# A change to a kernel

A Trainium2 kernel in Tile for eight cores. Each change is traced through the code before it is run; then its result is given, and at the end why.

## The kernel

This version passes the check below.

~~~python
import numpy as np
import ml_dtypes
import concourse.bass as bass
import concourse.tile as tile
from concourse import mybir
from concourse.libnrt import PhysicalAddress
from concourse.replica_groups import get_dma_mask_from_physical
from concourse.libnrt import logical_to_physical_core_id
F32 = mybir.dt.float32
BF16 = mybir.dt.bfloat16
ALU = mybir.AluOpType
ACTF = mybir.ActivationFunctionType
C_DECAY = 0.01 * 0.01
NH = 16
E = 8
def input_shard_spec():
    return {"L0_attn_x": (("core_a", "core_b"), None, None)}
def _tables():
    u = np.arange(256)
    c = C_DECAY
    pos = np.exp(c * u)
    neg = np.exp(-c * u)
    rows = np.concatenate([pos, neg])[None, :].astype(np.float32)
    scale = 1.0 / (np.sqrt(np.float32(128.0)) + 1e-8)
    p = np.arange(128)
    cst = np.zeros((128, 260), np.float32)
    for t in (0, 1):
        v = 128 * t + p
        f = pos if t == 0 else neg
        d = np.exp(-c * np.abs(v[:, None] - v[None, :]))
        cst[:, 128 * t:128 * t + 128] = d / (f[v][:, None] * f[v][None, :])
    for q in range(128):
        cst[q, 256 + (q % 32) // 8] = scale
    return rows, cst
def kernel(tc, ins, outs):
    nc = tc.nc
    out = outs[0]
    rows_np, cst_np = _tables()
    rows_d = nc.inline_tensor(rows_np)
    cst_d = nc.inline_tensor(cst_np)
    id_d = nc.inline_tensor(np.eye(128).astype(ml_dtypes.bfloat16))
    ET = mybir.EngineType
    with (
        tc.sbuf_pool(name="c", bufs=1) as cp,
        tc.sbuf_pool(name="w", bufs=2) as wp,
        tc.psum_pool(name="big", bufs=3) as pbig,
        tc.psum_pool(name="sm", bufs=2) as psm,
        tc.manual_schedule(engines={ET.PE, ET.DVE, ET.Activation, ET.Pool, ET.SP}),
    ):
        def S(shape, dt, name):
            return cp.tile(shape, dt, name=name)
        def PF(name):
            return psm.tile([128, 512], F32, name=name, tag="sm")
        def PB(name):
            return psm.tile([128, 512], BF16, name=name, tag="sm")
        V, A, G, T, Y = nc.vector, nc.scalar, nc.gpsimd, nc.tensor, nc.sync
        x_bf = S([128, 4, 128], BF16, "x_bf")
        dec = S([128, 512], F32, "dec")
        ident = S([128, 128], BF16, "ident")
        cst = S([128, 260], F32, "cst")
        diag = cst[:, 0:256]
        mask4 = cst[:, 256:260]
        wr = S([8, 128], BF16, "wr")
        W1T = [S([128, 1, 2048], BF16, "W1Ta"), S([128, 1, 2048], BF16, "W1Tb")]
        W2T = S([128, 4, 1024], BF16, "W2T")
        b1 = S([128, 128], BF16, "b1")
        wqkv = S([128, 4, 128], BF16, "wqkv")
        wd = S([128, 32], BF16, "wd")
        wu = S([32, 256], BF16, "wu")
        br = S([128, 8], BF16, "br")
        lnw = S([128, 128], BF16, "lnw")
        lnb = S([128, 128], BF16, "lnb")
        b2 = S([8, 128], BF16, "b2")
        zb = S([128, 512], BF16, "zb")
        ones = S([128, 128], BF16, "ones")
        mhalf = S([128, 4], F32, "mhalf")
        eps = S([128, 1], F32, "eps")
        junk = S([128, 1], F32, "junk")
        vA = S([128, 4, NH, 9], BF16, "vA")
        gat = [S([128, 8, 128], BF16, "gat0"), S([128, 8, 128], BF16, "gat1")]
        w1v = ins["L0_ffn_W1"].rearrange("e f h -> (e f) h")
        w2v = ins["L0_ffn_W2"].rearrange("e h f -> (e h) f")
        def row(nm, n):
            return ins[nm].rearrange("(o e) -> o e", o=1).to_broadcast([128, n])
        V.memset(eps[:], 1e-5)
        V.memset(zb[:], 0.0)
        Y.dma_start(out=x_bf[:], in_=ins["L0_attn_x"][0].rearrange("(a p) d -> p a d", p=128))
        Y.dma_start(out=W1T[0][:], in_=w1v[0:2048, :], transpose=True)
        A.dma_start(out=ident[:], in_=id_d[:, :])
        A.activation(junk[:], eps[:], ACTF.Sqrt)
        for g in range(4):
            G.dma_start(out=b1[32 * g:32 * g + 32, :], in_=ins["L0_ffn_b1"].rearrange("e (c f) -> (e c) f", f=128))
        G.dma_start(out=wr[:], in_=ins["L0_ffn_Wr"][:, :])
        for i in (1, 2):
            G.dma_start(out=wqkv[:, i, :], in_=ins["L0_attn_" + ("Wq", "Wk", "Wv")[i]][:, :])
        G.dma_start(out=wd[:], in_=ins["L0_attn_W_down_kv"][:, :])
        G.memset(ones[:], 1.0)
        G.memset(mhalf[:], -0.5)
        hv = V.snap(V.partition_id() % 2)
        ht = T.snap(T.partition_id() % 2)
        Y.dma_start(out=W1T[1][:], in_=w1v[2048:4096, :], transpose=True)
        Y.dma_start(out=W2T[:], in_=w2v[:, :], transpose=True)
        def own(hr, t):
            return x_bf[:, bass.ds(hr * 2 + t, 1), :]
        def oth(hr, t):
            return x_bf[:, bass.ds((1 - hr) * 2 + t, 1), :]
        wps = pbig.tile([128, 1024], F32, name="wps", tag="big")
        for i in range(6):
            T.matmul(wps[:, 0:512], zb[:, 0:128], zb[:], start=True, stop=True)
        st = S([128, 4, 6], F32, "st")
        mv = S([128, 4, 2], F32, "mv")
        ve = S([128, 4], F32, "ve")
        rstd = S([128, 4], F32, "rstd")
        xn = S([128, 4, 128], BF16, "xn")
        xnT = S([128, 512], BF16, "xnT")
        for t in range(2):
            V.bn_stats(st[:, t:t + 1, :], own(hv, t))
        for t in range(2):
            V.bn_aggr(mv[:, t, :], st[:, t, :])
        A.activation(ve[:, 0:2], mv[:, 0:2, 1], ACTF.Sqrt, bias=eps[:])
        V.reciprocal(rstd[:, 0:2], ve[:, 0:2])
        for t in range(2):
            V.tensor_scalar(xn[:, t:t + 1, :], own(hv, t), mv[:, t, 0:1], rstd[:, t:t + 1], ALU.subtract, ALU.mult)
        wrT = S([128, 8], BF16, "wrT")
        xT = S([128, 256], BF16, "xT")
        psx = PB("ps_x")
        T.transpose(psx[:, 256:264], wr[:], ident[0:8, 0:8])
        for t in range(2):
            T.transpose(psx[:, t * 128:(t + 1) * 128], own(ht, t), ident[:])
        gT = S([128, E, 4, 256], BF16, "gT")
        hps = {}
        def up_bias(e):
            for k in range(2):
                hps[e + k] = pbig.tile([128, 4, 256], F32, name="hp", tag="big")
                for m in range(2):
                    g = 32 * (2 * k + m)
                    r = g + (e + k) * 4 + 2 * m
                    T.matmul(hps[e + k][:, 2 * m:2 * m + 2, :], b1[g:g + 32, :], ident[g:g + 32, r:r + 2].unsqueeze(2).to_broadcast([32, 2, 256]), start=True, stop=False)
        def up_mm(e):
            for c in range(4):
                f0 = (e % 4) * 512 + c * 128
                T.matmul(hps[e][:, c, :], W1T[e // 4][:, 0, f0:f0 + 128], xnT[:, 0:256], start=False, stop=(c % 2 == 1))
        def gelu(e):
            A.activation(gT[:, e, :, :], hps[e][:], ACTF.Gelu)
        G.dma_start(out=wu[:, 0:128], in_=ins["L0_attn_W_up_k"][:, :])
        G.dma_start(out=wu[:, 128:256], in_=ins["L0_attn_W_up_v"][:, :])
        G.dma_start(out=br[:], in_=row("L0_ffn_br", 8))
        G.dma_start(out=wqkv[:, 0, :], in_=ins["L0_attn_Wq"][:, :])
        up_bias(0)
        psn = PB("ps_n")
        for t in range(2):
            T.transpose(psn[:, t * 128:(t + 1) * 128], xn[:, t, :], ident[:])
        V.tensor_copy(xnT[:, 0:256], psn[:, 0:256])
        up_mm(0)
        up_mm(1)
        gelu(0)
        gelu(1)
        V.tensor_copy(wrT[:], psx[:, 256:264])
        V.tensor_copy(xT[:], psx[:, 0:256])
        for t in range(2):
            V.bn_stats(st[:, 2 + t:3 + t, :], oth(hv, t))
        for t in range(2):
            V.bn_aggr(mv[:, 2 + t, :], st[:, 2 + t, :])
        V.tensor_scalar_add(ve[:, 2:4], mv[:, 2:4, 1], 1e-5)
        G.tensor_tensor(rstd[:, 2:4], ve[:, 2:4], mhalf[:, 0:2], ALU.pow)
        G.dma_start(out=dec[:], in_=rows_d[0:1, :].to_broadcast([128, 512]))
        G.dma_start(out=cst[:], in_=cst_d[:, :])
        G.memset(vA[:], 1.0)
        G.dma_start(out=b2[:], in_=ins["L0_ffn_b2"][:, :])
        G.dma_start(out=lnb[:], in_=row("L0_ffn_ln_b", 128))
        G.dma_start(out=lnw[:], in_=row("L0_ffn_ln_w", 128))
        G.dma_start(out=wqkv[:, 3, :], in_=ins["L0_attn_Wo"][:, :])
        hg = G.snap(G.partition_id() % 2)
        Sm = S([128, 8], F32, "Sm")
        lg = S([128, 2, 8], F32, "lg")
        lt = S([128, 2, 8], F32, "lt")
        mx = S([128, 2, 8], F32, "mx")
        dd = S([128, 2], F32, "dd")
        th = S([128, 2], F32, "th")
        w2 = S([128, 2], F32, "w2")
        cw = S([128, 8, 2], F32, "cw")
        cwb = S([128, 2, 8], BF16, "cwb")
        cwT = S([8, 256], BF16, "cwT")
        rps = PF("rps")
        T.matmul(rps[:, 0:8], ones[:], wrT[:], start=True, stop=True)
        for a in range(2):
            T.matmul(rps[:, 8 + a * 8:16 + a * 8], xT[:, a * 128:(a + 1) * 128], wrT[:], start=True, stop=True)
        sT = S([128, 128], BF16, "sT")
        aT = S([32, 128], BF16, "aT")
        mkv = S([128, 256], BF16, "mkv")
        pss = PF("ps_s")
        T.matmul(pss[:, 0:128], wqkv[:, 1, :], ident[:], start=True, stop=False)
        T.matmul(pss[:, 0:128], wqkv[:, 2, :], ident[:], start=False, stop=True)
        V.tensor_copy(Sm[:], rps[:, 0:8])
        V.tensor_copy(sT[:], pss[:, 0:128])
        for a in range(2):
            V.scalar_tensor_tensor(lt[:, a, :], Sm[:], mv[:, a, 0:1], rps[:, 8 + a * 8:16 + a * 8], ALU.mult, ALU.subtract, reverse1=True)
        up_bias(2)
        up_mm(2)
        psa = PF("ps_a")
        T.matmul(psa[0:32, 0:128], wd[:], sT[:], start=True, stop=True)
        V.tensor_copy(aT[:], psa[0:32, 0:128])
        for t in range(2):
            V.tensor_scalar(xn[:, 2 + t:3 + t, :], oth(hv, t), mv[:, 2 + t, 0:1], rstd[:, 2 + t:3 + t], ALU.subtract, ALU.mult)
        up_mm(3)
        gelu(2)
        gelu(3)
        psm_ = PF("ps_m")
        T.matmul(psm_[:, 0:256], aT[:], wu[:], start=True, stop=True)
        V.tensor_copy(mkv[:], psm_[:, 0:256])
        pst = PB("ps_t")
        for t in range(2):
            T.transpose(pst[:, t * 128:(t + 1) * 128], xn[:, 2 + t, :], ident[:])
        V.tensor_copy(xnT[:, 256:512], pst[:, 0:256])
        for a in range(2):
            V.scalar_tensor_tensor(lg[:, a, :], lt[:, a, :], rstd[:, a:a + 1], br[:], ALU.mult, ALU.add)
        for a in range(2):
            V.max(mx[:, a, :], lg[:, a, :])
        up_bias(4)
        up_mm(4)
        qsb = S([128, 2, 256], BF16, "qsb")
        qm = S([128, 2, 4, 256], BF16, "qm")
        qps = PF("qps")
        T.matmul(qps[:, 0:256], wqkv[:, 0, :], xnT[:, 0:256], start=True, stop=True)
        kT = S([128, 512], BF16, "kT")
        kps = PF("kps")
        T.matmul(kps[:], mkv[:, 0:128], xnT[:], start=True, stop=True)
        up_mm(5)
        gelu(4)
        gelu(5)
        dself = dec[:].rearrange("p (b u) -> p b u", b=4)[:, 0::3, :]
        V.tensor_tensor(qsb[:, 0, :].rearrange("p (b u) -> p b u", b=2), qps[:, 0:256].rearrange("p (b u) -> p b u", b=2), dself, ALU.mult)
        V.tensor_tensor(qsb[:, 1, :], qps[:, 0:256], dec[:, bass.ds(hv * 256, 256)], ALU.mult)
        V.tensor_tensor(kT[:, 0:256].rearrange("p (b u) -> p b u", b=2), kps[:, 0:256].rearrange("p (b u) -> p b u", b=2), dself, ALU.mult)
        V.scalar_tensor_tensor(kT[:, 256:512], kps[:, 256:512], float(np.exp(-C_DECAY * 256.0)), dec[:, bass.ds((1 - hv) * 256, 256)], ALU.mult, ALU.mult)
        V.tensor_sub(dd[:], mx[:, :, 0], mx[:, :, 1])
        vps = PF("vps")
        for t in range(4):
            T.matmul(vps[:, t * 128:(t + 1) * 128], xnT[:, t * 128:(t + 1) * 128], mkv[:, 128:256], start=True, stop=True)
        for j in range(4):
            V.tensor_scalar(qm[:, :, j, :], qsb[:], mask4[:, j:j + 1], None, ALU.mult)
        up_bias(6)
        up_mm(6)
        up_mm(7)
        gelu(6)
        A.activation(th[:], dd[:], ACTF.Tanh, scale=0.5)
        gelu(7)
        V.tensor_copy(vA[:, :, :, 0:8], vps[:].rearrange("p (t h d) -> p t h d", t=4, h=NH))
        V.tensor_scalar(w2[:], th[:], -0.5, 0.5, ALU.mult, ALU.add)
        for a in range(2):
            V.tensor_scalar(lt[:, a, :], lg[:, a, :], mx[:, a, 1:2], w2[:, a:a + 1], ALU.is_ge, ALU.mult)
            V.tensor_scalar(cw[:, :, a], lg[:, a, :], mx[:, a, 0:1], th[:, a:a + 1], ALU.is_ge, ALU.mult)
        V.tensor_add(cw[:], cw[:], lt[:].rearrange("p a e -> p e a"))
        V.tensor_copy(cwb[:], cw[:].rearrange("p e a -> p a e"))
        acc = S([128, 2, 128], F32, "acc")
        xnf = S([128, 2, 128], F32, "xnf")
        xlb = S([128, 2, 128], F32, "xlb")
        for a in range(2):
            G.tensor_scalar(xnf[:, a:a + 1, :], own(hg, a), mv[:, a, 0:1], rstd[:, a:a + 1], ALU.subtract, ALU.mult)
        for a in range(2):
            G.tensor_tensor(xlb[:, a:a + 1, :], own(hg, a), lnb[:].unsqueeze(1), ALU.add)
        for a in range(2):
            G.memset(gat[a][:], 0.0)
        base = S([128, 2, 128], F32, "base")
        fin = [S([128, 128], BF16, "fin0"), S([128, 128], BF16, "fin1")]
        oT = S([128, 2, 128], BF16, "oT")
        yps, tmps = {}, {}
        def moe_b2():
            psc = PB("ps_cw")
            for a in range(2):
                T.transpose(psc[0:8, a * 128:(a + 1) * 128], cwb[:, a, :], ident[:])
            V.tensor_copy(cwT[:], psc[0:8, 0:256])
            yp = PF("yb")
            for a in range(2):
                T.matmul(yp[:, a * 128:(a + 1) * 128], cwT[:, a * 128:(a + 1) * 128], b2[:], start=True, stop=True)
            V.tensor_add(acc[:], xnf[:], yp[:, 0:256].rearrange("p (a d) -> p a d", a=2))
        def moe_down(e):
            if e % 2 == 0:
                yps[e // 2] = psm.tile([128, 4, 128], F32, name="yp", tag="sm")
            yp = yps[e // 2]
            for a in range(2):
                for c in range(4):
                    T.matmul(yp[:, (e % 2) * 2 + a, :], gT[:, e, c, a * 128:(a + 1) * 128], W2T[:, c, e * 128:(e + 1) * 128], start=(c == 0), stop=(c == 3))
        def moe_add(k):
            tmp = wp.tile([128, 4, 128], F32, name="tmp", tag="tmp")
            V.tensor_tensor(tmp[:], yps[k][:], cw[:, 2 * k:2 * k + 2, :].rearrange("p e a -> p (e a)").unsqueeze(2).to_broadcast([128, 4, 128]), ALU.mult)
            for q in range(2):
                G.tensor_tensor(acc[:], acc[:], tmp[:, 2 * q:2 * q + 2, :], ALU.add)
        def moe_fin():
            st2 = S([128, 2, 6], F32, "st2")
            mv2 = S([128, 2, 2], F32, "mv2")
            ve2 = S([128, 2], F32, "ve2")
            rs2 = S([128, 2], F32, "rs2")
            for a in range(2):
                V.bn_stats(st2[:, a, :], acc[:, a, :])
            for a in range(2):
                V.bn_aggr(mv2[:, a, :], st2[:, a, :])
            V.tensor_scalar_add(ve2[:], mv2[:, :, 1], 1e-12)
            G.tensor_tensor(rs2[:], ve2[:], mhalf[:, 0:2], ALU.pow)
            V.scalar_tensor_tensor(base[:, 0, :], acc[:, 0, :], mv2[:, 0, 0:1], lnw[:], ALU.subtract, ALU.mult)
            V.scalar_tensor_tensor(base[:, 0, :], base[:, 0, :], rs2[:, 0:1], xlb[:, 0, :], ALU.mult, ALU.add)
            G.tensor_scalar(base[:, 1, :], acc[:, 1, :], mv2[:, 1, 0:1], rs2[:, 1:2], ALU.subtract, ALU.mult)
            G.tensor_tensor(base[:, 1, :], base[:, 1, :], lnw[:], ALU.mult)
            G.tensor_tensor(base[:, 1, :], base[:, 1, :], xlb[:, 1, :], ALU.add)
        tiles = []
        for a in range(2):
            n = [(a, 2, 0), (a, 2, 1), (a, 3, 0), (a, 3, 1), (a, 1 - a, 0), (a, 1 - a, 1)]
            d = [(a, a, 0), (a, a, 1)]
            tiles += [n[0], n[1], n[2], d[0], n[3], d[1], n[4], n[5]]
        NT = len(tiles)
        sps, exs, ops = {}, {}, {}
        def scores(i):
            a, kt, gp = tiles[i]
            var = 1 if kt >= 2 else 0
            sp = pbig.tile([128, 2, 4, 128], F32, name="sp", tag="big")
            sps[i] = sp
            for gg in range(2):
                g = gp * 2 + gg
                T.matmul(sp[:, gg, :, :], kT[32 * g:32 * g + 32, kt * 128:(kt + 1) * 128], qm[32 * g:32 * g + 32, var, :, a * 128:(a + 1) * 128], start=True, stop=True)
            if kt == a:
                V.tensor_tensor(sp[:].rearrange("p g j u -> p (g j) u"), sp[:].rearrange("p g j u -> p (g j) u"), diag[:, a * 128:(a + 1) * 128].unsqueeze(1).to_broadcast([128, 8, 128]), ALU.mult)
        def expo(i):
            ex = wp.tile([128, 8, 128], BF16, name="ex", tag="ex", bufs=4)
            exs[i] = ex
            A.activation(ex[:], sps[i][:].rearrange("p g j u -> p (g j) u"), ACTF.Exp)
        def av(i):
            a, kt, gp = tiles[i]
            if i % 8 == 0:
                ops[a] = PF("op")
            for hh in range(8):
                head = gp * 8 + hh
                T.matmul(ops[a][:, head * 9:head * 9 + 9], exs[i][:, hh, :], vA[:, kt, head, :], start=(i % 8 == 0 and hh == 0), stop=(i % 8 == 7 and hh == 7))
        rcs, ons = {}, {}
        def fin1(a):
            ov = ops[a][:, 0:144].rearrange("p (h d) -> p h d", d=9)
            rc = wp.tile([128, NH, 1], F32, name="rc", tag="rc")
            V.reciprocal(rc[:], ov[:, :, 8:9])
            on = wp.tile([128, NH, 8], BF16, name="on", tag="on")
            V.tensor_tensor(on[:], ov[:, :, 0:8], rc[:].to_broadcast([128, NH, 8]), ALU.mult)
            ons[a] = on
        def fin2(a):
            ps = PB("ps_ot")
            T.transpose(ps[:, 0:128], ons[a][:].rearrange("p h d -> p (h d)"), ident[:])
            V.tensor_copy(oT[:, a, :], ps[:, 0:128])
        def fin3(a):
            ps = PF("ps_f")
            T.matmul(ps[:, 0:128], oT[:, a, :], wqkv[:, 3, :], start=True, stop=True)
            V.tensor_add(fin[a][:], ps[:, 0:128], base[:, a, :])
        outv = out.rearrange("b s d -> (b s) d").rearrange("(r a p) d -> a p r d", r=8, p=128)
        def gather(cc, a):
            recv = cc.sems[a]
            for arm in tc.SwitchCoreId([ET.Pool]):
                rank = arm.logical % 8
                dst = arm.logical - rank
                me = arm.pa.phys
                dphys = logical_to_physical_core_id(dst, arm.node_id_4)
                dpa = PhysicalAddress.from_phys(dphys, node_id=arm.node_id_4)
                mask = get_dma_mask_from_physical(me, dphys)
                cc.remote_dma(gat[a][:, rank, :], fin[a][:], remote_sem=recv, pid=dpa.pnc, routing_id=dpa.rid, dma_engine_mask=mask)
                if rank == 0:
                    tot = 0
                    for r in range(8):
                        tot += bin(get_dma_mask_from_physical(logical_to_physical_core_id(dst + r, arm.node_id_4), dphys)).count("1")
                    cc.wait_inc(recv, tot, acquire=[gat[a][:]])
            Y.dma_start(out=outv[a], in_=gat[a][:])
        def warm(n):
            for _ in range(n):
                T.matmul(ops[1][:, 256:512], zb[:, 0:128], zb[:, 0:256], start=False, stop=False)
        with tc.collective(replica_groups=[list(range(8))], shared_outs=[gat[0][:], gat[1][:]], sems=2) as cc:
            extra = {
                0: [(moe_down, 2)],
                1: [(moe_down, 3), (moe_add, 1)],
                2: [(moe_down, 4)],
                3: [(moe_down, 5), (moe_add, 2)],
                4: [(moe_down, 6)],
                5: [(moe_down, 7), (moe_add, 3)],
                6: [(warm, 4), (fin2, 0)],
                7: [],
            }
            scores(0)
            scores(1)
            moe_b2()
            moe_down(0)
            moe_down(1)
            moe_add(0)
            expo(0)
            expo(1)
            for k in range(8):
                if k < 7:
                    scores(2 * k + 2)
                    scores(2 * k + 3)
                if k == 7:
                    fin3(0)
                    gather(cc, 0)
                av(2 * k)
                for f, arg in extra[k]:
                    f(arg)
                av(2 * k + 1)
                if k == 3:
                    fin1(0)
                if k == 5:
                    moe_fin()
                if k < 7:
                    expo(2 * k + 2)
                    expo(2 * k + 3)
            fin1(1)
            fin2(1)
            fin3(1)
            gather(cc, 1)
~~~

## The check

Each version is built for the chip and then run in the instruction-level simulator with its race detector on. The run must end, and the outputs must be finite and agree with the reference within bounds. A version can fail by a data race, a semaphore race, a deadlock, NaN or inf, wrong values, a read of memory that it has not written, or a refusal by the build. The simulator fills memory that was never written with NaN and refuses most reads of bytes that still belong to an earlier tile. Tile gives a tile its slot at its first write; tiles of one tag take their slots in the order in which the code first writes them, while other ready work may be reordered; a deadlock over slots is found when the kernel is built.

## Change 1, to the kernel above

~~~diff
--- before.py
+++ after.py
@@ -62,7 +62,7 @@
         mask4 = cst[:, 256:260]
         wr = S([8, 128], BF16, "wr")
         W1T = [S([128, 1, 2048], BF16, "W1Ta"), S([128, 1, 2048], BF16, "W1Tb")]
-        W2T = S([128, 4, 1024], BF16, "W2T")
+        W2T = [S([128, 4, 512], BF16, "W2Ta"), S([128, 4, 512], BF16, "W2Tb")]
         b1 = S([128, 128], BF16, "b1")
         wqkv = S([128, 4, 128], BF16, "wqkv")
         wd = S([128, 32], BF16, "wd")
@@ -88,25 +88,35 @@
         Y.dma_start(out=W1T[0][:], in_=w1v[0:2048, :], transpose=True)
         A.dma_start(out=ident[:], in_=id_d[:, :])
         A.activation(junk[:], eps[:], ACTF.Sqrt)
-        for g in range(4):
-            G.dma_start(out=b1[32 * g:32 * g + 32, :], in_=ins["L0_ffn_b1"].rearrange("e (c f) -> (e c) f", f=128))
+        b1v = ins["L0_ffn_b1"].rearrange("e (c f) -> (e c) f", f=128)
+        for g in range(2, 4):
+            A.dma_start(out=b1[32 * g:32 * g + 32, :], in_=b1v)
+        A.dma_start(out=wqkv[:, 1, :], in_=ins["L0_attn_Wk"][:, :])
+        A.dma_start(out=wqkv[:, 2, :], in_=ins["L0_attn_Wv"][:, :])
+        for g in range(2):
+            G.dma_start(out=b1[32 * g:32 * g + 32, :], in_=b1v)
         G.dma_start(out=wr[:], in_=ins["L0_ffn_Wr"][:, :])
-        for i in (1, 2):
-            G.dma_start(out=wqkv[:, i, :], in_=ins["L0_attn_" + ("Wq", "Wk", "Wv")[i]][:, :])
         G.dma_start(out=wd[:], in_=ins["L0_attn_W_down_kv"][:, :])
+        G.dma_start(out=wu[:, 0:128], in_=ins["L0_attn_W_up_k"][:, :])
+        G.dma_start(out=wu[:, 128:256], in_=ins["L0_attn_W_up_v"][:, :])
         G.memset(ones[:], 1.0)
         G.memset(mhalf[:], -0.5)
+        G.dma_start(out=br[:], in_=row("L0_ffn_br", 8))
+        G.dma_start(out=cst[:], in_=cst_d[:, :])
+        G.memset(vA[:], 1.0)
         hv = V.snap(V.partition_id() % 2)
-        ht = T.snap(T.partition_id() % 2)
+        Y.dma_start(out=dec[:], in_=rows_d[0:1, :].to_broadcast([128, 512]))
         Y.dma_start(out=W1T[1][:], in_=w1v[2048:4096, :], transpose=True)
-        Y.dma_start(out=W2T[:], in_=w2v[:, :], transpose=True)
+        Y.dma_start(out=W2T[0][:], in_=w2v[0:512, :], transpose=True)
+        Y.dma_start(out=W2T[1][:], in_=w2v[512:1024, :], transpose=True)
         def own(hr, t):
             return x_bf[:, bass.ds(hr * 2 + t, 1), :]
         def oth(hr, t):
             return x_bf[:, bass.ds((1 - hr) * 2 + t, 1), :]
         wps = pbig.tile([128, 1024], F32, name="wps", tag="big")
-        for i in range(6):
+        for i in range(9):
             T.matmul(wps[:, 0:512], zb[:, 0:128], zb[:], start=True, stop=True)
+        ht = T.snap(T.partition_id() % 2)
         st = S([128, 4, 6], F32, "st")
         mv = S([128, 4, 2], F32, "mv")
         ve = S([128, 4], F32, "ve")
@@ -118,59 +128,68 @@
         for t in range(2):
             V.bn_aggr(mv[:, t, :], st[:, t, :])
         A.activation(ve[:, 0:2], mv[:, 0:2, 1], ACTF.Sqrt, bias=eps[:])
+        A.dma_start(out=wqkv[:, 0, :], in_=ins["L0_attn_Wq"][:, :])
         V.reciprocal(rstd[:, 0:2], ve[:, 0:2])
         for t in range(2):
             V.tensor_scalar(xn[:, t:t + 1, :], own(hv, t), mv[:, t, 0:1], rstd[:, t:t + 1], ALU.subtract, ALU.mult)
-        wrT = S([128, 8], BF16, "wrT")
-        xT = S([128, 256], BF16, "xT")
-        psx = PB("ps_x")
-        T.transpose(psx[:, 256:264], wr[:], ident[0:8, 0:8])
-        for t in range(2):
-            T.transpose(psx[:, t * 128:(t + 1) * 128], own(ht, t), ident[:])
         gT = S([128, E, 4, 256], BF16, "gT")
         hps = {}
-        def up_bias(e):
+        def up_tile(e):
+            hps[e] = pbig.tile([128, 4, 256], F32, name="hp", tag="big")
+        def up_bias(e, first):
             for k in range(2):
-                hps[e + k] = pbig.tile([128, 4, 256], F32, name="hp", tag="big")
                 for m in range(2):
                     g = 32 * (2 * k + m)
                     r = g + (e + k) * 4 + 2 * m
-                    T.matmul(hps[e + k][:, 2 * m:2 * m + 2, :], b1[g:g + 32, :], ident[g:g + 32, r:r + 2].unsqueeze(2).to_broadcast([32, 2, 256]), start=True, stop=False)
-        def up_mm(e):
+                    st_ = first or k == 1
+                    T.matmul(hps[e + k][:, 2 * m:2 * m + 2, :], b1[g:g + 32, :], ident[g:g + 32, r:r + 2].unsqueeze(2).to_broadcast([32, 2, 256]), start=st_, stop=not st_)
+        def up_mm(e, first):
             for c in range(4):
                 f0 = (e % 4) * 512 + c * 128
-                T.matmul(hps[e][:, c, :], W1T[e // 4][:, 0, f0:f0 + 128], xnT[:, 0:256], start=False, stop=(c % 2 == 1))
+                T.matmul(hps[e][:, c, :], W1T[e // 4][:, 0, f0:f0 + 128], xnT[:, 0:256], start=(first and c % 2 == 0), stop=(not first and c % 2 == 1))
         def gelu(e):
             A.activation(gT[:, e, :, :], hps[e][:], ACTF.Gelu)
-        G.dma_start(out=wu[:, 0:128], in_=ins["L0_attn_W_up_k"][:, :])
-        G.dma_start(out=wu[:, 128:256], in_=ins["L0_attn_W_up_v"][:, :])
-        G.dma_start(out=br[:], in_=row("L0_ffn_br", 8))
-        G.dma_start(out=wqkv[:, 0, :], in_=ins["L0_attn_Wq"][:, :])
-        up_bias(0)
+        up_tile(0)
+        up_tile(1)
+        up_bias(0, True)
         psn = PB("ps_n")
         for t in range(2):
             T.transpose(psn[:, t * 128:(t + 1) * 128], xn[:, t, :], ident[:])
         V.tensor_copy(xnT[:, 0:256], psn[:, 0:256])
-        up_mm(0)
-        up_mm(1)
+        up_mm(0, False)
+        up_mm(1, False)
         gelu(0)
         gelu(1)
-        V.tensor_copy(wrT[:], psx[:, 256:264])
-        V.tensor_copy(xT[:], psx[:, 0:256])
         for t in range(2):
             V.bn_stats(st[:, 2 + t:3 + t, :], oth(hv, t))
         for t in range(2):
             V.bn_aggr(mv[:, 2 + t, :], st[:, 2 + t, :])
         V.tensor_scalar_add(ve[:, 2:4], mv[:, 2:4, 1], 1e-5)
         G.tensor_tensor(rstd[:, 2:4], ve[:, 2:4], mhalf[:, 0:2], ALU.pow)
-        G.dma_start(out=dec[:], in_=rows_d[0:1, :].to_broadcast([128, 512]))
-        G.dma_start(out=cst[:], in_=cst_d[:, :])
-        G.memset(vA[:], 1.0)
         G.dma_start(out=b2[:], in_=ins["L0_ffn_b2"][:, :])
         G.dma_start(out=lnb[:], in_=row("L0_ffn_ln_b", 128))
         G.dma_start(out=lnw[:], in_=row("L0_ffn_ln_w", 128))
         G.dma_start(out=wqkv[:, 3, :], in_=ins["L0_attn_Wo"][:, :])
         hg = G.snap(G.partition_id() % 2)
+        wrT = S([128, 8], BF16, "wrT")
+        xT = S([128, 256], BF16, "xT")
+        psx = PB("ps_x")
+        T.transpose(psx[:, 256:264], wr[:], ident[0:8, 0:8])
+        for t in range(2):
+            T.transpose(psx[:, t * 128:(t + 1) * 128], own(ht, t), ident[:])
+        sT = S([128, 128], BF16, "sT")
+        aT = S([32, 128], BF16, "aT")
+        mkv = S([128, 256], BF16, "mkv")
+        pss = PF("ps_s")
+        T.matmul(pss[:, 0:128], wqkv[:, 1, :], ident[:], start=True, stop=False)
+        T.matmul(pss[:, 0:128], wqkv[:, 2, :], ident[:], start=False, stop=True)
+        V.tensor_copy(wrT[:], psx[:, 256:264])
+        V.tensor_copy(xT[:], psx[:, 0:256])
+        V.tensor_copy(sT[:], pss[:, 0:128])
+        up_tile(2)
+        up_mm(2, True)
+        for t in range(2):
+            V.tensor_scalar(xn[:, 2 + t:3 + t, :], oth(hv, t), mv[:, 2 + t, 0:1], rstd[:, 2 + t:3 + t], ALU.subtract, ALU.mult)
         Sm = S([128, 8], F32, "Sm")
         lg = S([128, 2, 8], F32, "lg")
         lt = S([128, 2, 8], F32, "lt")
@@ -181,43 +200,23 @@
         cw = S([128, 8, 2], F32, "cw")
         cwb = S([128, 2, 8], BF16, "cwb")
         cwT = S([8, 256], BF16, "cwT")
-        rps = PF("rps")
-        T.matmul(rps[:, 0:8], ones[:], wrT[:], start=True, stop=True)
-        for a in range(2):
-            T.matmul(rps[:, 8 + a * 8:16 + a * 8], xT[:, a * 128:(a + 1) * 128], wrT[:], start=True, stop=True)
-        sT = S([128, 128], BF16, "sT")
-        aT = S([32, 128], BF16, "aT")
-        mkv = S([128, 256], BF16, "mkv")
-        pss = PF("ps_s")
-        T.matmul(pss[:, 0:128], wqkv[:, 1, :], ident[:], start=True, stop=False)
-        T.matmul(pss[:, 0:128], wqkv[:, 2, :], ident[:], start=False, stop=True)
-        V.tensor_copy(Sm[:], rps[:, 0:8])
-        V.tensor_copy(sT[:], pss[:, 0:128])
-        for a in range(2):
-            V.scalar_tensor_tensor(lt[:, a, :], Sm[:], mv[:, a, 0:1], rps[:, 8 + a * 8:16 + a * 8], ALU.mult, ALU.subtract, reverse1=True)
-        up_bias(2)
-        up_mm(2)
+        up_tile(3)
+        up_bias(2, False)
         psa = PF("ps_a")
         T.matmul(psa[0:32, 0:128], wd[:], sT[:], start=True, stop=True)
         V.tensor_copy(aT[:], psa[0:32, 0:128])
-        for t in range(2):
-            V.tensor_scalar(xn[:, 2 + t:3 + t, :], oth(hv, t), mv[:, 2 + t, 0:1], rstd[:, 2 + t:3 + t], ALU.subtract, ALU.mult)
-        up_mm(3)
         gelu(2)
+        up_mm(3, False)
         gelu(3)
+        pst = PB("ps_t")
+        for t in range(2):
+            T.transpose(pst[:, t * 128:(t + 1) * 128], xn[:, 2 + t, :], ident[:])
+        V.tensor_copy(xnT[:, 256:512], pst[:, 0:256])
         psm_ = PF("ps_m")
         T.matmul(psm_[:, 0:256], aT[:], wu[:], start=True, stop=True)
         V.tensor_copy(mkv[:], psm_[:, 0:256])
-        pst = PB("ps_t")
-        for t in range(2):
-            T.transpose(pst[:, t * 128:(t + 1) * 128], xn[:, 2 + t, :], ident[:])
-        V.tensor_copy(xnT[:, 256:512], pst[:, 0:256])
-        for a in range(2):
-            V.scalar_tensor_tensor(lg[:, a, :], lt[:, a, :], rstd[:, a:a + 1], br[:], ALU.mult, ALU.add)
-        for a in range(2):
-            V.max(mx[:, a, :], lg[:, a, :])
-        up_bias(4)
-        up_mm(4)
+        up_tile(4)
+        up_mm(4, True)
         qsb = S([128, 2, 256], BF16, "qsb")
         qm = S([128, 2, 4, 256], BF16, "qm")
         qps = PF("qps")
@@ -225,33 +224,48 @@
         kT = S([128, 512], BF16, "kT")
         kps = PF("kps")
         T.matmul(kps[:], mkv[:, 0:128], xnT[:], start=True, stop=True)
-        up_mm(5)
-        gelu(4)
-        gelu(5)
         dself = dec[:].rearrange("p (b u) -> p b u", b=4)[:, 0::3, :]
         V.tensor_tensor(qsb[:, 0, :].rearrange("p (b u) -> p b u", b=2), qps[:, 0:256].rearrange("p (b u) -> p b u", b=2), dself, ALU.mult)
         V.tensor_tensor(qsb[:, 1, :], qps[:, 0:256], dec[:, bass.ds(hv * 256, 256)], ALU.mult)
         V.tensor_tensor(kT[:, 0:256].rearrange("p (b u) -> p b u", b=2), kps[:, 0:256].rearrange("p (b u) -> p b u", b=2), dself, ALU.mult)
         V.scalar_tensor_tensor(kT[:, 256:512], kps[:, 256:512], float(np.exp(-C_DECAY * 256.0)), dec[:, bass.ds((1 - hv) * 256, 256)], ALU.mult, ALU.mult)
+        up_tile(5)
+        up_bias(4, False)
+        gelu(4)
+        up_mm(5, False)
+        gelu(5)
+        rps = PF("rps")
+        T.matmul(rps[:, 0:8], ones[:], wrT[:], start=True, stop=True)
+        for a in range(2):
+            T.matmul(rps[:, 8 + a * 8:16 + a * 8], xT[:, a * 128:(a + 1) * 128], wrT[:], start=True, stop=True)
+        V.tensor_copy(Sm[:], rps[:, 0:8])
+        for a in range(2):
+            V.scalar_tensor_tensor(lt[:, a, :], Sm[:], mv[:, a, 0:1], rps[:, 8 + a * 8:16 + a * 8], ALU.mult, ALU.subtract, reverse1=True)
+        up_tile(6)
+        up_mm(6, True)
+        for j in range(4):
+            V.tensor_scalar(qm[:, :, j, :], qsb[:], mask4[:, j:j + 1], None, ALU.mult)
+        for a in range(2):
+            V.scalar_tensor_tensor(lg[:, a, :], lt[:, a, :], rstd[:, a:a + 1], br[:], ALU.mult, ALU.add)
+        for a in range(2):
+            V.max(mx[:, a, :], lg[:, a, :])
         V.tensor_sub(dd[:], mx[:, :, 0], mx[:, :, 1])
         vps = PF("vps")
         for t in range(4):
             T.matmul(vps[:, t * 128:(t + 1) * 128], xnT[:, t * 128:(t + 1) * 128], mkv[:, 128:256], start=True, stop=True)
-        for j in range(4):
-            V.tensor_scalar(qm[:, :, j, :], qsb[:], mask4[:, j:j + 1], None, ALU.mult)
-        up_bias(6)
-        up_mm(6)
-        up_mm(7)
+        up_tile(7)
+        up_bias(6, False)
         gelu(6)
+        up_mm(7, False)
         A.activation(th[:], dd[:], ACTF.Tanh, scale=0.5)
         gelu(7)
-        V.tensor_copy(vA[:, :, :, 0:8], vps[:].rearrange("p (t h d) -> p t h d", t=4, h=NH))
         V.tensor_scalar(w2[:], th[:], -0.5, 0.5, ALU.mult, ALU.add)
         for a in range(2):
             V.tensor_scalar(lt[:, a, :], lg[:, a, :], mx[:, a, 1:2], w2[:, a:a + 1], ALU.is_ge, ALU.mult)
             V.tensor_scalar(cw[:, :, a], lg[:, a, :], mx[:, a, 0:1], th[:, a:a + 1], ALU.is_ge, ALU.mult)
         V.tensor_add(cw[:], cw[:], lt[:].rearrange("p a e -> p e a"))
         V.tensor_copy(cwb[:], cw[:].rearrange("p e a -> p a e"))
+        V.tensor_copy(vA[:, :, :, 0:8], vps[:].rearrange("p (t h d) -> p t h d", t=4, h=NH))
         acc = S([128, 2, 128], F32, "acc")
         xnf = S([128, 2, 128], F32, "xnf")
         xlb = S([128, 2, 128], F32, "xlb")
@@ -273,19 +287,19 @@
             yp = PF("yb")
             for a in range(2):
                 T.matmul(yp[:, a * 128:(a + 1) * 128], cwT[:, a * 128:(a + 1) * 128], b2[:], start=True, stop=True)
-            V.tensor_add(acc[:], xnf[:], yp[:, 0:256].rearrange("p (a d) -> p a d", a=2))
+            V.tensor_add(acc[:], acc[:], yp[:, 0:256].rearrange("p (a d) -> p a d", a=2))
         def moe_down(e):
             if e % 2 == 0:
                 yps[e // 2] = psm.tile([128, 4, 128], F32, name="yp", tag="sm")
             yp = yps[e // 2]
             for a in range(2):
                 for c in range(4):
-                    T.matmul(yp[:, (e % 2) * 2 + a, :], gT[:, e, c, a * 128:(a + 1) * 128], W2T[:, c, e * 128:(e + 1) * 128], start=(c == 0), stop=(c == 3))
-        def moe_add(k):
+                    T.matmul(yp[:, (e % 2) * 2 + a, :], gT[:, e, c, a * 128:(a + 1) * 128], W2T[e // 4][:, c, (e % 4) * 128:(e % 4 + 1) * 128], start=(c == 0), stop=(c == 3))
+        def moe_add(k, first=False):
             tmp = wp.tile([128, 4, 128], F32, name="tmp", tag="tmp")
             V.tensor_tensor(tmp[:], yps[k][:], cw[:, 2 * k:2 * k + 2, :].rearrange("p e a -> p (e a)").unsqueeze(2).to_broadcast([128, 4, 128]), ALU.mult)
             for q in range(2):
-                G.tensor_tensor(acc[:], acc[:], tmp[:, 2 * q:2 * q + 2, :], ALU.add)
+                G.tensor_tensor(acc[:], xnf[:] if first and q == 0 else acc[:], tmp[:, 2 * q:2 * q + 2, :], ALU.add)
         def moe_fin():
             st2 = S([128, 2, 6], F32, "st2")
             mv2 = S([128, 2, 2], F32, "mv2")
@@ -306,7 +320,7 @@
         for a in range(2):
             n = [(a, 2, 0), (a, 2, 1), (a, 3, 0), (a, 3, 1), (a, 1 - a, 0), (a, 1 - a, 1)]
             d = [(a, a, 0), (a, a, 1)]
-            tiles += [n[0], n[1], n[2], d[0], n[3], d[1], n[4], n[5]]
+            tiles += [n[0], n[1], n[2], n[3], d[0], n[4], d[1], n[5]]
         NT = len(tiles)
         sps, exs, ops = {}, {}, {}
         def scores(i):
@@ -367,42 +381,50 @@
             for _ in range(n):
                 T.matmul(ops[1][:, 256:512], zb[:, 0:128], zb[:, 0:256], start=False, stop=False)
         with tc.collective(replica_groups=[list(range(8))], shared_outs=[gat[0][:], gat[1][:]], sems=2) as cc:
-            extra = {
-                0: [(moe_down, 2)],
-                1: [(moe_down, 3), (moe_add, 1)],
-                2: [(moe_down, 4)],
-                3: [(moe_down, 5), (moe_add, 2)],
-                4: [(moe_down, 6)],
-                5: [(moe_down, 7), (moe_add, 3)],
-                6: [(warm, 4), (fin2, 0)],
-                7: [],
-            }
             scores(0)
+            moe_down(0)
             scores(1)
-            moe_b2()
-            moe_down(0)
             moe_down(1)
-            moe_add(0)
+            scores(2)
+            moe_add(0, True)
+            moe_down(2)
+            moe_down(3)
+            moe_add(1)
             expo(0)
             expo(1)
-            for k in range(8):
-                if k < 7:
-                    scores(2 * k + 2)
-                    scores(2 * k + 3)
-                if k == 7:
-                    fin3(0)
-                    gather(cc, 0)
+            expo(2)
+            extra = [
+                [(moe_down, 4)],
+                [(moe_down, 5), (moe_add, 2)],
+                [(moe_down, 6)],
+                [(moe_down, 7), (moe_add, 3)],
+                [(warm, 4)],
+                [(warm, 4)],
+                [(warm, 2)],
+            ]
+            for k in range(7):
+                scores(2 * k + 3)
+                if k < 6:
+                    scores(2 * k + 4)
                 av(2 * k)
                 for f, arg in extra[k]:
                     f(arg)
                 av(2 * k + 1)
                 if k == 3:
                     fin1(0)
+                if k == 4:
+                    moe_b2()
+                    moe_fin()
                 if k == 5:
-                    moe_fin()
-                if k < 7:
-                    expo(2 * k + 2)
-                    expo(2 * k + 3)
+                    fin2(0)
+                if k == 6:
+                    fin3(0)
+                    gather(cc, 0)
+                expo(2 * k + 3)
+                if k < 6:
+                    expo(2 * k + 4)
+            av(14)
+            av(15)
             fin1(1)
             fin2(1)
             fin3(1)
~~~

### Trace

1. The hunks in order.
 - W2T becomes two tiles [128,4,512] on two transposes.
 - b1 rows 64–127 and wqkv 0, 1, 2 move to the ACT queue; dec moves to SP; wu, br, cst and the vA memset come earlier on Pool.
 - The warm-up grows to 9 matmuls, and `ht` is snapped after them.
 - `up_bias`/`up_mm` gain `first`; `up_tile` makes the "big" tiles.
 - psx, pss, rps, pst and the qm/lg work are reordered (tag "sm").
 - `moe_add(0, True)` starts acc from xnf; `moe_b2` adds into acc.
 - Tile order is n0,n1,n2,n3,d0,n4,d1,n5; the main loop is re-pipelined three scores deep; warm runs at k=4,5,6.

2. W2T. `w2v` is "(e h) f", 1024 rows by 512, and each expert has 128 rows. `in_=w2v[0:512, :]` gives experts 0–3, the second half experts 4–7. The reader uses `W2T[e // 4][:, c, (e % 4) * 128:...]`: e=0 gives tile 0 columns 0–127, e=5 tile 1 columns 128–255, e=7 tile 1 columns 384–511. Bytes are the same: 2×4×512 against 4×1024. All plain transposes stay on the SP queue, hence one transposing stream, so the wait that the Trainium skill's DMA page requires between two transposing streams does not arise.

3. Moved loads. Is an HWDGE queue allowed to take them? The skill's DMA page ties casts to Pool. dec is F32 from an fp32 constant, so it has no cast. b1 and wqkv are BF16; the printed lines load x, W1 and W2 from the same input set into BF16 tiles over SP without a cast, which points to bf16 inputs; the DRAM dtypes of b1, Wq, Wk and Wv are not printed. All four b1 blocks are still written (g=2,3 on ACT, g=0,1 on Pool), and wqkv slices 0,1,2,3 each once. `row` is defined before br uses it, `hv` is snapped before own(hv), and `ht` before own(ht) in psx. vA is memset to 1.0 before the copy into columns 0:8, so column 8 keeps the ones.

4. Accumulation flags. An hp tile is [128,4,256] F32, two banks; chunks 0,1 lie in bank 0 and 2,3 in bank 1. For e=2, `up_mm(2, True)`: c=0 start=True clears the bank's bits and writes columns 0–255; c=1 start=False meets clear bits and overwrites 256–511; c=2, c=3 do likewise in bank 1. Nothing stops yet. Then `up_bias(2, False)`, k=0: `st_` is False, so start=False, stop=True over 512 columns whose bits are set: it adds. For k=1 start=True opens hp3, and `up_mm(3, False)` adds with stop at c=1 and c=3. For e=0, first=True gives bias-first on both tiles. Does c=1 need its own start? No: the skill's PSUM page lets a later group in a bank begin without one when columns are disjoint and bits clear. gelu(2) follows the k=0 bias in code, gelu(3) follows up_mm(3). Every pair closes before it is read.

5. Row tiles. The bias with K=32 at g=32 writes bank 1 after full-array chunks wrote it. Could they overlap? The full matmul occupies every row group, so the 32-row tile shares rows with it, and the PSUM page says MATMULs complete in program order. Bias tiles at 0, 32, 64, 96 each go to a different bank.

6. "big" slots, three. wps 0, hp0 1, hp1 2, hp2 0 (after warm-up), hp3 1 (gelu 0), hp4 2 (gelu 1), hp5 0 (gelu 2), hp6 1 (gelu 3), hp7 2 (gelu 4), sp0 0 (gelu 5), sp1 1 (gelu 6), sp2 2 (gelu 7). Each releasing gelu precedes on ACT and depends only on earlier PE work. In the loop scores(2k+3) needs expo(2k) and scores(2k+4) needs expo(2k+1). k=0: expo(0), expo(1) were issued before the loop. k=3: scores 9, 10 need expo 6, 7, issued at the ends of k=1 and k=2. k=6: scores(15) needs expo(12), issued at k=4. No cycle.

7. "ex" slots, four. expo(2k+3) waits for av(2k-1), expo(2k+4) for av(2k); both precede in code. The last are expo(15), then av(14), av(15). All 16 indices are covered.

8. "sm" slots, two, in first-write order: psn, psx, pss (psn freed by the xnT copy), psa (psx freed by wrT, xT copies), pst (sT copy), psm_ (aT copy), qps (xnT copy), kps (mkv copy), rps (qsb ops), vps (kT ops), yp0 (lt ops), yp1 (vA copy). Does the vA copy, now placed after cwb, stall against moe_down(2)? It needs th; th needs dd and sits behind gelu(6), whose matmuls precede. moe_down(2) comes later on PE, so nothing circular. ops[0] at av(0) takes yp0's slot after moe_add(0); yp2 follows moe_add(1), yp3 follows moe_add(2), ops[1] at av(8) follows moe_add(3). psc at k=4 needs ops[0] freed by fin1(0) at k=3; yb needs the cwT copy; ps_ot at k=5 needs yb's add; ps_f at k=6 needs the oT copy; the later ps_ot needs the fin[0] add. Every release precedes on DVE.

9. DVE order against PE. The diagonal tiles are now 4, 6, 12, 14. scores(4) at k=0 puts a DVE multiply after moe_add(1), whose yps come from moe_down 2, 3 issued earlier on PE. scores(12) at k=4 precedes moe_b2's copy. No backward wait.

10. warm and av. `ops[1]` first exists at av(8), and extra[4] runs just after av(8). That av's start cleared the bank, so warm's zeros overwrite columns 256–511, then add zero. fin1 reads 0:144 only. Heads accumulate through av(15) with the single start. The new tile order still meets each (kt, gp) once per a.

11. acc. The first write is `G.tensor_tensor(acc, xnf, tmp[0:2])`; xnf is written earlier on Pool. moe_add(1..3) add, then moe_b2 reads acc on DVE at k=4, after moe_add(3) at k=3; Tile orders the two engines by the tile's accesses. moe_fin follows, and base is ready before fin3(0) at k=6. The sum is xnf + experts + bias, only reassociated.

12. Gather 0 now stands at k=6, after fin3(0). Pool has nothing afterwards except gather 1, so rank 0's wait on Pool blocks no local producer; sems[0] and sems[1] remain separate and the expected total is unchanged.

13. Weighing. No step leaves a fault. The riskiest new access is the bias added after the matmuls in hp2, hp4 and hp6; it is closed by `start=(first and c % 2 == 0)` together with `start=st_` False for k=0. The residual doubt is the unprinted dtype of the inputs moved to ACT. The forecast is a pass.

Verdict before the run: it passes the check (chance of passing: 88 in 100).

### Result

The version passed the check.

## Why change 1 passed

A near version read memory that it had not written, or went out of bounds:

~~~text
concourse.bass_interp.WorkerFailure: Worker process crashed during simulation: 1 (exit code 1), 2 (exit code 1), 3 (exit code 1), 4 (exit code 1), 5 (exit code 1), 6 (exit code 1), 7 (exit code 1), 8 (exit code 1)
Worker 1 raised ValueError: b1_120: access pattern [[4096, 4], [1, 4096]] at element offset 0, with 2-byte elements, spans bytes [0, 8192) of each partition, counted from the tensor's first byte there, but the tensor's bytes there are [0, 256). On trn2 a run past the end does not wrap into the next partition: it lands on whatever is allocated after the tensor in the same one. Keep the access inside the tensor, or allocate one tensor that covers the whole range
[cut]
~~~

From that version to this one:

~~~diff
--- before.py
+++ after.py
@@ -89,8 +89,11 @@
         A.dma_start(out=ident[:], in_=id_d[:, :])
         A.activation(junk[:], eps[:], ACTF.Sqrt)
+        b1v = ins["L0_ffn_b1"].rearrange("e (c f) -> (e c) f", f=128)
+        for g in range(2, 4):
+            A.dma_start(out=b1[32 * g:32 * g + 32, :], in_=b1v)
         A.dma_start(out=wqkv[:, 1, :], in_=ins["L0_attn_Wk"][:, :])
         A.dma_start(out=wqkv[:, 2, :], in_=ins["L0_attn_Wv"][:, :])
-        A.dma_start(out=wqkv[:, 0, :], in_=ins["L0_attn_Wq"][:, :])
-        G.dma_start(out=b1[:].rearrange("(g r) f -> g r f", g=4), in_=ins["L0_ffn_b1"].rearrange("e (c f) -> (e c) f", f=128).unsqueeze(0).to_broadcast([4, 32, 128]))
+        for g in range(2):
+            G.dma_start(out=b1[32 * g:32 * g + 32, :], in_=b1v)
         G.dma_start(out=wr[:], in_=ins["L0_ffn_Wr"][:, :])
         G.dma_start(out=wd[:], in_=ins["L0_attn_W_down_kv"][:, :])
@@ -126,4 +129,5 @@
             V.bn_aggr(mv[:, t, :], st[:, t, :])
         A.activation(ve[:, 0:2], mv[:, 0:2, 1], ACTF.Sqrt, bias=eps[:])
+        A.dma_start(out=wqkv[:, 0, :], in_=ins["L0_attn_Wq"][:, :])
         V.reciprocal(rstd[:, 0:2], ve[:, 0:2])
         for t in range(2):
~~~

The change most easily breaks where it moves the b1 load. `up_bias` reads `b1[g:g + 32, :]` at partitions 0, 32, 64 and 96, so the 32 bias rows must stand four times down the partitions. This version writes each copy with its own DMA: `for g in range(2, 4): A.dma_start(out=b1[32 * g:32 * g + 32, :], in_=b1v)` and the matching `for g in range(2)` on Pool. Each destination is a plain 32-partition slice, 256 bytes per partition.

The near version used one DMA into `b1[:].rearrange("(g r) f -> g r f", g=4)`. Its message gives `[[4096, 4], [1, 4096]]` at 2 bytes: four leading steps, with 32·128 = 4096 elements run inside one partition, bytes [0, 8192) where b1 has [0, 256). The rule, in the message and in the Trainium skill's SBUF and DMA pages, is that later dims do not move to other partitions. The per-block slices keep the partition in dim 0.

The other delicate spot is the late bias: `start=(first and c % 2 == 0)` opens each bank, and for k=0 `start=st_` is False, so `up_bias(2, False)` adds to hp2.

On a chip. No chip run of this version is shown, and a pass in the simulator leaves that open.

The trace in hindsight. Step 3 covers the load where the near version failed: it counts four b1 blocks, g=2,3 on ACT and g=0,1 on Pool, each written. It did not test the partition form of the destination. Step 4 carries the accumulation.

Step 5 holds for "Bias tiles at 0, 32, 64, 96 each go to a different bank". Each of the four writes one bank; `m` picks the bank within a tile and k the tile, so one `up_bias` call writes banks 0 and 1 of two tiles.

Step 8's list recounts: twelve first writes up to yp1, each from the third on taking the slot that the tile two places before it has freed.

The pass settles step 3's dtype doubt for the build; that step rested on unprinted DRAM dtypes. Step 12 is false where it speaks of "rank 0's wait on Pool": `cc.wait_inc` here only declares the count that will arrive and holds no engine, and it is the later read of `gat[a]` by `Y.dma_start(out=outv[a], in_=gat[a][:])` that waits for it. Its conclusion, that no local producer is blocked, still holds.

To carry over. When one load that repeats a block down the partitions is split or merged, check that each SBUF side of the DMA takes its partitions from dim 0 alone, and that every copy a matmul reads at its own start partition is still written.
